# A change to a kernel

A Trainium2 kernel in raw Bass. Each change is traced through the code before it is run; then its result is given, and at the end why.

## The inputs

From the reference program:

~~~python
kernel_name = 'mk_perceiver_d2_seqx_r4_526a19'
~~~

The reference program's inputs, by name, type and shape:

~~~text
x: float32 [16, 64, 256]
ctx_1024: float32 [16, 256, 256]
fside_BxSxS2_0: float32 [16, 64, 256]
mask_BxSxS2_ik1: int32 [16, 64, 256]
L0_xattn_wq_k: float32 [256, 256]
L0_xattn_wq_b: float32 [256]
L0_xattn_wk_k: float32 [256, 256]
L0_xattn_wk_b: float32 [256]
L0_xattn_wv_k: float32 [256, 256]
L0_xattn_wv_b: float32 [256]
L0_xattn_wo_k: float32 [256, 256]
L0_xattn_wo_b: float32 [256]
L0_attn_Wq: float32 [256, 256]
L0_attn_bq: float32 [256]
L0_attn_Wk: float32 [256, 256]
L0_attn_bk: float32 [256]
L0_attn_Wv: float32 [256, 256]
L0_attn_bv: float32 [256]
L0_attn_Wr: float32 [256, 512]
L0_attn_br: float32 [512]
L0_attn_Wo: float32 [256, 256]
L0_attn_bo: float32 [256]
L0_ffn_gate_w: float32 [8, 256]
L0_ffn_gate_b: float32 [8]
L0_ffn_expert_w: float32 [8, 256, 256]
L0_ffn_expert_b: float32 [8, 256]
L1_xattn_W_q: float32 [256, 256]
L1_xattn_b_q: float32 [256]
L1_xattn_W_k: float32 [256, 256]
L1_xattn_b_k: float32 [256]
L1_xattn_W_v: float32 [256, 256]
L1_xattn_b_v: float32 [256]
L1_xattn_W_o: float32 [256, 256]
L1_xattn_b_o: float32 [256]
L1_attn_a_params: float32 [128]
L1_attn_B_w: float32 [256, 256]
L1_attn_C_w: float32 [256, 256]
L1_attn_D: float32 [256]
L1_ffn_norm1_w: float32 [256]
L1_ffn_Wq: float32 [256, 256]
L1_ffn_Wk: float32 [256, 64]
L1_ffn_Wv: float32 [256, 64]
L1_ffn_Wo: float32 [256, 256]
L1_ffn_norm2_w: float32 [256]
L1_ffn_router_w: float32 [256, 8]
L1_ffn_router_b: float32 [8]
L1_ffn_W1: float32 [8, 256, 1024]
L1_ffn_b1: float32 [8, 1024]
L1_ffn_W2: float32 [8, 256, 1024]
L1_ffn_b2: float32 [8, 1024]
L1_ffn_W3: float32 [8, 1024, 256]
L1_ffn_b3: float32 [8, 256]
~~~

## The kernel

This version passes the check below. Parts that the changes do not touch are left out, as marked.

~~~python
from contextlib import ExitStack
import numpy as np
import concourse.bass as bass
from concourse import mybir
F32 = mybir.dt.float32
F16 = mybir.dt.float16
I32 = mybir.dt.int32
U32 = mybir.dt.uint32
ALU = mybir.AluOpType
ACT = mybir.ActivationFunctionType
AX = mybir.AxisListType
P = 128
SEQS, SEQ, D = 16, 64, 256
KEYS = 256
TOKENS = SEQS * SEQ
TILES = TOKENS // P
DC = D // P
HEADS, DH = 16, 16
PAIRS = HEADS // 2
ROT = 32
EXPERTS = 8
FF = 1024
# ... lines 23 to 30 stand in the diff
AHEAD = 8
# ... lines 32 to 34 left out
INNER_STEPS = TILES + 4
# ... lines 36 to 42 stand in the diff
    "xa1": {"wq": 512, "wk": 512, "wv": 512, "wo": 512, "bq": 2, "bk": 2, "bv": D, "bo": D},
# ... lines 44 to 50 stand in the diff
    def __init__(self, sem, base):
        self.sem, self.base = sem, base
def hold(eng, signal, n):
    if isinstance(n, int) and n <= 0:
        return
    eng.wait_ge(signal.sem, n + (signal.base + CREDIT))
# ... lines 57 to 67 left out
def live(k, lag, n):
    return 0 <= k - lag < n if isinstance(k, int) else True
class Chain:
    def __init__(self, eng, sem):
        self.eng, self.sem, self.n = eng, sem, 0
    def link(self, ins):
        ins.then_inc(self.sem, 1)
        self.n += 1
        self.eng.wait_ge(self.sem, self.n)
    def mark(self, ins):
        ins.then_inc(self.sem, 1)
        self.n += 1
    def join(self):
        self.eng.wait_ge(self.sem, self.n)
# ... lines 82 to 86 left out
def build(nc, t):
    ctx = ExitStack()
    with ctx:
        def sb(name, cols, dt=F32):
            return ctx.enter_context(nc.sbuf_tensor(name, [P, cols], dt))
# ... lines 92 to 98 stand in the diff
            if pack in STAGED:
                whole = arena[:, taken:taken + cols]
# ... lines 101 to 104 left out
            at = 0
# ... lines 106 to 110 left out
        ident = W["const"]["ident"]
        x = sb("x", TILES * D)
        xn_all = sb("xn_all", TILES * D)
        xt_all = sb("xt_all", DC * TOKENS)
        XT = xt_all[:, :].rearrange("p (c n) -> p c n", c=DC)
        xn = sb("xn", D)
# ... lines 117 to 119 left out
        rstd = sb("rstd", 1)
# ... lines 121 to 123 left out
        probs = sb("probs", 2 * PAIRS * KEYS)
        pt = sb("pt", 2 * PAIRS * 2 * P)
# ... lines 126 to 128 left out
        neg = sb("neg", 2 * KEYS)
        kbuf = sb("kbuf", 4 * 1024, F16)
        vbuf = sb("vbuf", 4 * 512, F16)
        qbuf = sb("qbuf", 4 * 2048, F16)
        def k_part(part, s):
            return kbuf[:, (2 * part + s) * 1024:(2 * part + s + 1) * 1024]
        def v_part(part, s):
            return vbuf[:, (2 * part + s) * 512:(2 * part + s + 1) * 512]
# ... lines 137 to 145 left out
        obuf = sb("obuf", 2 * 2 * P)
# ... lines 147 to 149 left out
        acc = scratch[:, 0:2 * DC * P]
# ... lines 151 to 157 stand in the diff
        topi = sb("topi", TILES * 8, U32)
        topf = sb("topf", TILES * 8)
        hot = sb("hot", TILES * EXPERTS)
        hot2 = sb("hot2", TILES * EXPERTS)
# ... lines 162 to 168 stand in the diff
        lam = sb("lam", 8)
# ... lines 170 to 177 left out
        vsum = rot
# ... lines 179 to 207 stand in the diff
            for name, count in counts.items():
                if name not in shared:
                    shared[name] = [sem(name), 0]
                out[name] = Signal(*shared[name])
                shared[name][1] += count
            return out
        def each(count, names):
            return {name: count for name in names.split()}
# ... lines 216 to 221 left out
        inner_counts = {
            **each(TILES, "qk_projected qk_copied v_projected v_summed scored maxima exped p_scaled pv_done o_normed "
                          "projected resid"), **each(2 * TILES, "p_turned pt_copied"), **rows_turned}
        G = {
# ... lines 226 to 230 left out
            "xa1": signals({**cross_counts, "maxima": 2 * SEQS, "kept": TILES}),
# ... lines 232 to 238 stand in the diff
        load_sems = {name: sem(f"loaded_{name}") for name in loads}
        loaded = {a: (load_sems[name], 16 * len(of)) for name, of in loads.items() for a in of}
        ctx_loaded = [sem(f"ctx_loaded{s}") for s in range(2)]
# ... lines 242 to 256 stand in the diff
        dve_chain, pool_chain = sem("dve_chain"), sem("pool_chain")
        dve_passed, pool_passed, act_passed, sp_passed = (sem(e + "_passed") for e in ("dve", "pool", "act", "sp"))
        made = sem("made")
# ... lines 260 to 263 left out
        def tile(ap, h):
            return ap[:, bass.ts(h, D)]
        XA = ["xa0", "xa1"]
# ... lines 267 to 276 stand in the diff
                sp.sem_inc(counter, CREDIT)
            sp.dma_start(x[:, :], t["x"]).then_inc(loaded["x"][0], 16)
            for name in ("const", "xa0", "sa", "ffn", "four", "ssm"):
                sp.dma_start(W[name]["whole"], t[name]).then_inc(loaded[name][0], 16)
            def load_context(st, b, s):
                hold(sp, G[st]["v_projected"], b - 1)
                sp.sem_inc(sp_passed, 1)
                c = ctx_t[:, s * DC * KEYS:(s + 1) * DC * KEYS]
                src = t["ctx"][bass.ds(b, 1), :, :].rearrange("b p n -> (b p) n")
                sp.dma_start(c, src).then_inc(ctx_loaded[s], 16)
# ... lines 287 to 297 left out
            if "xa0" in RUN:
# ... lines 299 to 302 left out
                        load_mask(k - 1, 1 - s)
# ... lines 304 to 366 stand in the diff
            sp.wait_ge(stored, 16 * TILES)
        @block.tensor
        def _(pe):
# ... lines 370 to 381 left out
            def split_product(dst, a, b, first=True, final=True):
                pe.matmul(dst, a[0], b[0], start=first, stop=False)
                pe.matmul(dst, a[0], b[1], start=False, stop=False)
                return pe.matmul(dst, a[1], b[0], start=False, stop=final)
# ... lines 386 to 520 left out
            def inner(st):
# ... lines 522 to 614 left out
                def turn(i):
# ... lines 616 to 623 stand in the diff
                        values(k - 1)
# ... lines 625 to 719 left out
                    last.then_inc(g["summed"].sem, 1)
# ... lines 721 to 767 left out
            for i in range(TILES):
                if i >= 2:
                    pe.wait_ge(prep_dve, 8 + i - 1)
# ... lines 771 to 822 stand in the diff
                hold(act, g["o_turned"], h + 1)
# ... lines 824 to 829 left out
                   .then_inc(g["xt"].sem, 1)
            skewed(act, TILES, 0, lambda k, s, h: copy_turned(G["ln"], k))
            def cross(st):
                g, w = G[st], W[st]
                act.wait_ge(*loaded[st])
                def copy_keys(b, s):
                    hold(act, g["k_projected"], b + 1)
                    for hf in range(2):
                        last = act.activation(k32[:, s * 512 + hf * KEYS:s * 512 + (hf + 1) * KEYS],
                                              AB[:, hf * KEYS:(hf + 1) * KEYS], ACT.Identity,
                                              bias=w["bk"][:, hf:hf + 1])
# ... lines 841 to 891 left out
            def inner(st, scale):
# ... lines 893 to 899 left out
                def exps(i, heads):
                    hold(act, g["maxima"], i + 1)
                    s = i % 2
                    for n in heads:
                        p = probs[:, s * 2048 + n * SEQ:s * 2048 + (n + 1) * SEQ]
                        o = (n // 4) * 512 + (n % 4) * SEQ
                        last = act.activation(p, p if st == "la" else S[:, o:o + SEQ], ACT.Exp, scale=scale,
                                              bias=mx[:, s * HEADS + n:s * HEADS + n + 1],
# ... lines 908 to 910 left out
                for k in range(INNER_STEPS):
                    if live(k, 4, TILES):
                        i = k - 4
# ... lines 914 to 922 stand in the diff
                        exps(k - 1, range(HEADS // 2))
                    if live(k, 3, TILES) and st == "la":
                        hold(act, g["resid"], k - 2)
                        hold(act, g["rstd"], k - 3)
                        act.activation(junk[:, :], tile(xn_all, k - 3), ACT.Square, scale=D ** -0.5,
                                       accum_out=mv[:, 0:1]).then_inc(g["squared"].sem, 1)
# ... lines 929 to 967 left out
            if "rope" in RUN:
                g = G["rope"]
                def step(k, s, h):
                    if live(k, 0, TILES):
                        hold(act, g["rstd"], k)
                        act.activation(junk[:, :], tile(xn_all, k), ACT.Square, scale=D ** -0.5,
                                       accum_out=mv[:, 0:1]).then_inc(g["squared"].sem, 1)
# ... lines 975 to 978 left out
            if "la" in RUN:
# ... lines 980 to 1010 stand in the diff
            for i, value in enumerate((-0.5, LN_EPS, RMS_EPS)):
                pool.memset(half[:, i:i + 1], value).then_inc(made, 1)
# ... lines 1013 to 1020 stand in the diff
                pool.tensor_tensor(out, var[:, :], half[:, 0:1], ALU.pow).then_inc(g[signal].sem, 1)
            def settle():
                pool.sem_inc(pool_passed, 1)
            def root_of_variance(g, h):
                inverse_root(g, h, 1, mv[:, 1:2], "stats", "rstd")
            def add_bias(g, h, bias, ready):
                hold(pool, ready, h + 1)
                pool.tensor_tensor(tile(x, h), tile(x, h), bias, ALU.add).then_inc(g["biased"].sem, 1)
            def ln_step(k, s, h):
# ... lines 1030 to 1051 stand in the diff
                def negate_mask(b, s, h):
# ... lines 1053 to 1055 left out
                    pool.tensor_scalar(neg[:, s * KEYS:(s + 1) * KEYS], mask_i[:, s * KEYS:(s + 1) * KEYS],
                                       1.0e9, -1.0e9, ALU.mult, ALU.add).then_inc(G["xa0"]["negated"].sem, 1)
# ... lines 1058 to 1063 left out
                def step(k, s, h):
# ... lines 1065 to 1073 left out
                    if st == "xa1" and live(k, 3, SEQS) and s == 0:
# ... lines 1075 to 1083 stand in the diff
                g, w, prev = G[st], W[st], G[PREV[st]]
                pool.wait_ge(*loaded[st])
                for k in range(INNER_STEPS):
# ... lines 1087 to 1089 left out
                    if live(k, 3, TILES):
                        if st == "sa":
                            root_of_variance(g, k - 3)
                        else:
# ... lines 1094 to 1111 stand in the diff
            if "sa" in RUN:
                inner("sa")
            if "ffn" in RUN:
# ... lines 1115 to 1121 left out
                while m < SEQ:
                    lo, hi = slice(0, m), slice(m, 2 * m)
# ... lines 1124 to 1142 left out
                pool.sem_inc(tables, 1)
                chain.restart()
# ... lines 1145 to 1152 stand in the diff
                cross("xa1")
# ... lines 1154 to 1166 left out
            if "rope" in RUN:
                def rope_step(k, s, h):
                    hold(pool, G["rope"]["roped"], k - 1)
                    inverse_root(G["rope"], k, 2, mv[:, 0:1], "squared", "rstd", rstd2[:, s:s + 1])
                    chain.restart()
# ... lines 1172 to 1184 stand in the diff
                for rank in range(2):
                    pool.indirect_dma_start(fetched[:, 2 * i + rank, :], None, y_rows[:, :],
# ... lines 1187 to 1189 left out
        def _(dve):
# ... lines 1191 to 1193 left out
            K = W["const"]
# ... lines 1195 to 1202 left out
                   .then_inc(g["normed"].sem, 1)
# ... lines 1204 to 1207 left out
                dve.tensor_tensor(tile(x, h), src, tile(x, h), ALU.add).then_inc(g["resid"].sem, 1)
# ... lines 1209 to 1303 left out
            def inner(st, scale):
# ... lines 1305 to 1352 left out
                        last.then_inc(g["shifted"].sem, 1)
# ... lines 1354 to 1383 left out
                for k in range(INNER_STEPS):
# ... lines 1385 to 1391 left out
                    if live(k, 3, TILES):
# ... lines 1393 to 1395 left out
                        else:
                            hold(dve, g["projected"], k - 2)
                            dve.tensor_tensor(tile(xn_all, k - 3), M[:, 256:512], tile(xn_all, k - 3), ALU.add)\
                               .then_inc(g["resid"].sem, 1)
                    if live(k, 0, TILES):
                        copy_queries_and_keys(k)
                    if live(k, 3, TILES):
                        hold(dve, g["turned"], k - 3)
                        if st == "sa":
# ... lines 1405 to 1412 stand in the diff
                        copy_turns(k)
                    chain.restart()
            def choose(bias, mm):
                dve.wait_ge(prep_mm, mm)
                dve.tensor_scalar(gateT[0:8, :], S[0:8, 0:TOKENS], bias[0:8, :], None, ALU.add).then_inc(prep_dve, 1)
# ... lines 1418 to 1540 left out
            chain.link(dve.tensor_tensor(by_tile(logit[:, :]), by_tile(S[:, 0:64]), tiles_of(w["router_b"]), ALU.add))
# ... lines 1542 to 1560 left out
            above, blocks_of, ends, starts = route[:, 128:192], route[:, 72:80], route[:, 80:88], route[:, 88:96]
            chain.link(dve.tensor_tensor(by_tile(above), S[:, 1024:1032].unsqueeze(2).broadcast_to([P, 8, 8]),
                                         tiles_of(K["steps"]), ALU.is_gt))
            chain.link(dve.tensor_reduce(blocks_of, by_tile(above), AX.X, ALU.add))
            chain.link(dve.tensor_tensor_scan(ends, ones[:, 0:8], blocks_of, 0.0, ALU.mult, ALU.add))
            chain.mark(dve.tensor_tensor(starts, ends, blocks_of, ALU.subtract))
            past = route[:, 192:384]
# ... lines 1568 to 1574 stand in the diff
            spots = route[:, 576:592].rearrange("p (t r) -> p t r", r=2)
            for rank, src in ((0, hot), (1, hot2)):
# ... lines 1577 to 1591 left out
            dve.tensor_copy(combT[0:8, :], AB[0:8, 0:TOKENS]).then_inc(prep_dve, 1)
            hold(dve, G["la"]["summed_up"], TILES)
            for i in range(TILES):
                dve.wait_ge(prep_mm, 8 + i)
# ... lines 1596 to 1621 stand in the diff
                xt = tile(x, i)
                chain.link(dve.scalar_tensor_tensor(out=xt, in0=fetched[:, 2 * i, :], scalar=weights[:, 1, i:i + 1],
                                                    in1=xt, op0=ALU.mult, op1=ALU.add))
                dve.scalar_tensor_tensor(out=xt, in0=fetched[:, 2 * i + 1, :], scalar=weights[:, 0, i:i + 1],
                                         in1=xt, op0=ALU.mult, op1=ALU.add).then_inc(finished, 1)
# ... lines 1627 to 1632 left out
def padded(a):
    out = np.zeros((P, a.shape[1]), a.dtype)
    out[:a.shape[0]] = a
    return out
def by_parity(wo):
    return wo.reshape(PAIRS, 2, DH, D).transpose(0, 2, 1, 3).reshape(P, 2, D)
def constants():
# ... lines 1640 to 1645 left out
    c["par_s"] = np.where(p[:, None] < 2 * DH, par, rot_par)
# ... lines 1647 to 1652 stand in the diff
    half = D // 2
# ... lines 1654 to 1675 left out
def lay_out(v):
# ... lines 1677 to 1706 left out
    wk = f["Wk"].reshape(D, 4, DH)[:, groups].reshape(D, D)
# ... lines 1708 to 1730 stand in the diff
    import concourse.bacc as bacc
# ... lines 1732 to 1738 left out
~~~

## The check

Each version is built for the chip and then run in the instruction-level simulator with its race detector on. The run must end, and the outputs must be finite and agree with the reference within bounds. A version can fail by a data race, a semaphore race, a deadlock, NaN or inf, wrong values, a read of memory that it has not written, or a refusal by the build. The simulator fills memory that was never written with NaN and refuses most reads of bytes that still belong to an earlier tile.

## Change 1, to the kernel above

~~~diff
--- before.py
+++ after.py
@@ -23,8 +23,7 @@
 FT = FF // P
 CHUNK = 512
 CHUNKS = TOKENS // CHUNK
-PIECE = 512
-PIECES = DC * 2 * FF // PIECE + FT * D // PIECE
+EXPERT = DC * 2 * FF + FT * D
 BLOCK = 128
 BLOCKS = (2 * TOKENS + EXPERTS * (BLOCK - 1)) // BLOCK
 RING = 3
@@ -36,7 +35,7 @@
 SA_SCALE, LA_SCALE = (DH + ROT) ** -0.5, DH ** -0.5
 PACKS = {
     "const": {"ident": P, "par_x": 2, "par_s": 2, "par_o": 32, "iota": 24, "causal": SEQ, "tri": P, "cos": P, "sin": P,
-              "before": P, "steps": 8},
+              "before": P, "steps": 8, "lane": 1},
     "xa0": {"wq": 512, "wk": 512, "wv": 512, "wo": 512, "bq": 2, "bk": 2, "bv": D, "bo": D},
     "sa": {"wq": 512, "wk": 512, "wr": 1024, "wv": 512, "wo": 512, "bq": 4, "bk": 2, "br": 4, "bv": D, "bo": D},
     "ffn": {"gate_w": 16, "gate_b": 1, "we": 4096, "be": 16},
@@ -44,7 +43,7 @@
     "ssm": {"bw": 512, "ct": 512, "a": 1, "d": D},
     "four": {"fwd": 512, "inv": 512, "sines": P},
     "la": {"wq": 512, "wk": 512, "wv": 512, "wo": 512, "norm1": D, "norm2": D},
-    "moe": {"router_w": 16, "router_b": 8, "b3": D},
+    "moe": {"router_w": 16, "router_b": 8, "b3": D, "b12": 512},
 }
 STAGED = ("xa0", "sa", "ffn", "xa1", "ssm", "four", "la")
 class Signal:
@@ -92,7 +91,7 @@
         def sem(name):
             return ctx.enter_context(nc.semaphore(name))
         W = {}
-        arena = sb("arena", RING * PIECES * PIECE)
+        arena = sb("arena", RING * EXPERT)
         taken = 0
         for pack, fields in PACKS.items():
             cols = sum(fields.values())
@@ -151,7 +150,6 @@
         relu = scratch[:, 512:1024]
         spread, turned_r = scratch[:, 768:1024], obuf
         blocks, keys, turns = q32, k32[:, 0:256], k32[:, 512:1024]
-        qsplit = sb("qsplit", 512, F16)
         counts = sb("counts", EXPERTS)
         bec = sb("bec", 2 * EXPERTS)
         top = sb("top", TILES * 8)
@@ -162,7 +160,6 @@
         logit = sb("logit", TILES * EXPERTS)
         gateT = sb("gateT", TOKENS)
         ones = sb("ones", P)
-        half_ident = sb("half_ident", P, F16)
         two = sb("two", 1)
         wb = sb("wb", DC * D)
         cg = sb("cg", DC * D)
@@ -179,29 +176,29 @@
         comb = sb("comb", TILES * EXPERTS)
         combT = gateT
         wgt = sb("wgt", TILES * 4)
-        ring = [arena[:, i * PIECES * PIECE:(i + 1) * PIECES * PIECE].bitcast(F16).rearrange("p (j n) -> p j n", j=PIECES)
-                for i in range(RING)]
-        piece_in = sb("piece_in", 2 * PIECE)
-        piece_out = sb("piece_out", 4 * PIECE, F16)
-        row_parts = [probs[:, o:o + 1024].bitcast(F16) for o in (1024, 3072)]
+        ring = [arena[:, i * EXPERT:(i + 1) * EXPERT] for i in range(RING)]
+        zeros = sb("zeros", D)
+        kept_rows = [probs[:, (1024, 3072)[i % 2] + (i // 2) * D:(1024, 3072)[i % 2] + (i // 2 + 1) * D] for i in range(TILES)]
         slots, owner = neg[:, 64:64 + 2 * TILES].bitcast(U32), neg[:, 0:24].bitcast(I32)
-        block_rows = qbuf[:, 4096:4096 + AHEAD * 2 * D].rearrange("p (s n) -> p s n", s=AHEAD)
-        block_bias = kbuf[:, :].bitcast(F32)[:, 0:RING * 2 * FT].rearrange("p (s n) -> p s n", s=RING)
-        block_x = qbuf[:, 2048:2048 + 2 * 512].rearrange("p (s n) -> p s n", s=2)
+        place_of, ends_of = neg[:, 24:48].bitcast(I32), neg[:, 48:56].bitcast(I32)
+        block_rows = qbuf[:, 4096:4096 + AHEAD * 2 * D].bitcast(F32).rearrange("p (s n) -> p s n", s=AHEAD)
+        block_x = qbuf[:, 2048:2048 + 2 * 2 * D].bitcast(F32).rearrange("p (s n) -> p s n", s=2)
         gated = ctx_t
-        product = probs[:, 0:FT * BLOCK]
-        hid = pt[:, :].bitcast(F16)[:, 0:4 * FT * BLOCK].rearrange("p (s a n) -> p s a n", s=2, a=2)
+        hidden_rows = probs[:, 0:2 * FF].rearrange("p (s n) -> p s n", s=2)
+        hidden_cols = pt[:, 0:2 * FF].rearrange("p (s n) -> p s n", s=2)
+        choice = obuf[:, :].rearrange("p (s n) -> p s n", s=4)
         block_out = vbuf[:, :].bitcast(F32)[:, 0:2 * D].rearrange("p (s n) -> p s n", s=2)
         fetched = pt[:, :].rearrange("p (s n) -> p s n", n=D)
         route = kbuf[:, :].bitcast(F32)[:, 64:704]
+        owners = route[:, 96:120]
         ps = ctx.enter_context(nc.psum_tensor("ps", [P, 8 * 512], F32))
         S = ps[:, 0:2048]
         AB = ps[:, 2048:3072]
         M = ps[:, 3072:3584]
         C = ps[:, 3584:4096]
         sums = [ps[:, o:o + D] for o in (3072, 3584)]
-        turned_rows = [ps[:, o:o + 256].bitcast(F16) for o in (3072, 3584)]
-        block_sums = [ps[:, o:o + D] for o in (2048, 2560)]
+        turned_rows = [M[:, i * D:(i + 1) * D] for i in range(2)]
+        block_sums = [C[:, i * D:(i + 1) * D] for i in range(2)]
         shared = {}
         def signals(counts):
             out = {}
@@ -232,7 +229,8 @@
             "ssm": signals(each(TILES, "x_copied v_projected rotated summed modulated projected biased resid stats "
                                        "rstd normed")),
             "rope": signals(each(TILES, "squared rstd roped turned xt")),
-            "la": signals({**inner_counts, **each(TILES, "shifted squared summed_up row_hi row_lo")}),
+            "la": signals({**inner_counts, **each(TILES, "shifted squared summed_up")}),
+            "blocks": signals({"summed": BLOCKS}),
         }
         loads = {"first": ["x", "const"], "xa0": ["xa0"], "sa": ["sa"], "ffn": ["ffn"], "ssm": ["four", "ssm"],
                  "late": ["xa1", "la", "moe"]}
@@ -242,15 +240,14 @@
         mask_loaded = [sem(f"mask_loaded{s}") for s in range(2)]
         def ctx_count(st, h):
             return 16 * (h + 1) + (16 * (SEQS // 2) if st == "xa1" else 0)
-        piece_loaded = [sem(f"piece_loaded{s}") for s in range(2)]
-        piece_stored = [sem(f"piece_stored{s}") for s in range(2)]
-        piece_hi, piece_split = sem("piece_hi"), sem("piece_split")
         routed, placed, ranked, scattered = sem("routed"), sem("placed"), sem("ranked"), sem("scattered")
         weights_in = [sem(f"weights_in{s}") for s in range(RING)]
+        weights_ready = sem("weights_ready")
         rows_in = [sem(f"rows_in{s}") for s in range(AHEAD)]
         rows_turned_, x_taken, hidden_done, silued, gated_done = (
             sem(n) for n in ("block_turned", "block_x", "block_hidden", "block_silu", "block_gated"))
-        hid_hi, hid_done, summed, out_taken = (sem(n) for n in ("hid_hi", "hid_done", "block_summed", "block_taken"))
+        chosen_, h_turned, ht_act, ht_dve, out_taken = (
+            sem(n) for n in ("block_chosen", "block_h_turned", "block_ht_act", "block_ht_dve", "block_taken"))
         out_stored = [sem(f"out_stored{s}") for s in range(2)]
         fetch_done = [sem(f"fetch_done{s}") for s in range(TILES)]
         finished, cleared = sem("finished"), sem("cleared")
@@ -267,10 +264,7 @@
         PREV = {"xa0": "ln", "sa": "xa0", "ffn": "sa", "xa1": "ffn", "ssm": "xa1", "rope": "ssm", "la": "rope"}
         ORDER = ["ln", "xa0", "sa", "ffn", "xa1", "ssm", "rope", "la", "moe"]
         RUN = ORDER
-        XA1_PIECES = 2 * INNER_STEPS + 2 * (TILES + 1)
-        LA_PIECES = XA1_PIECES + 2 * (SEQS + 4)
-        LA_EXTRA = EXPERTS * PIECES - LA_PIECES - INNER_STEPS
-        w_parts, x_rows, y_rows = t["w_parts"], t["x_rows"], t["y_rows"]
+        x_rows, y_rows = t["x_rows"], t["y_rows"]
         @block.sync
         def _(sp):
             for counter, _ in shared.values():
@@ -304,63 +298,32 @@
                 skewed(sp, SEQS, 1, load_step)
             for name in ("xa1", "la", "moe"):
                 sp.dma_start(W[name]["whole"], t[name]).then_inc(loaded[name][0], 16)
-            def load_piece(c):
-                if c < EXPERTS * PIECES:
-                    if c >= 2:
-                        sp.wait_ge(piece_split, c - 1)
-                    sp.dma_start(piece_in[:, (c % 2) * PIECE:(c % 2 + 1) * PIECE], t["w"][c, :, :])\
-                      .then_inc(piece_loaded[c % 2], 16)
-            def pass_piece(c):
-                sp.wait_ge(piece_split, c + 1)
-                sp.dma_start(w_parts[c, :, :], piece_out[:, (c % 2) * 2 * PIECE:(c % 2 + 1) * 2 * PIECE])\
-                  .then_inc(piece_stored[c % 2], 16)
-                load_piece(c + 2)
+            def load_expert(e):
+                sp.dma_start(ring[e % RING], t["w"][e, :, :]).then_inc(weights_in[e % RING], 16)
             hold(sp, G["xa0"]["v_projected"], SEQS)
             load_context("xa1", 0, 0)
             load_context("xa1", 1, 1)
-            sp.wait_ge(made, 6)
+            sp.wait_ge(made, 5)
             sp.dma_start(x_rows.rearrange("(b p) n -> p b n", p=BLOCK),
-                         piece_out[:, 0:2 * D].unsqueeze(1).broadcast_to([BLOCK, BLOCKS, 2 * D])).then_inc(cleared, 16)
-            load_piece(0)
-            load_piece(1)
-            for c in range(XA1_PIECES):
-                pass_piece(c)
-            for k in range(SEQS + 4):
-                pass_piece(XA1_PIECES + 2 * k)
-                pass_piece(XA1_PIECES + 2 * k + 1)
-                if k + 2 < SEQS:
-                    load_context("xa1", k + 2, k % 2)
-            for c in range(LA_PIECES, EXPERTS * PIECES):
-                pass_piece(c)
-            for s in range(2):
-                sp.wait_ge(piece_stored[s], 16 * EXPERTS * PIECES // 2)
+                         zeros[:, :].unsqueeze(1).broadcast_to([BLOCK, BLOCKS, D])).then_inc(cleared, 16)
+            for k in range(2, SEQS):
+                load_context("xa1", k, k % 2)
+            hold(sp, G["xa1"]["resid"], TILES)
+            load_expert(0)
+            load_expert(1)
+            hold(sp, G["la"]["xt"], TILES)
+            load_expert(2)
+            for e in range(RING):
+                sp.wait_ge(weights_in[e], 16)
+                sp.sem_inc(weights_ready, 1)
             sp.wait_ge(routed, 2)
-            def load_weights(b):
-                e = sp.value_load(owner[0:1, b:b + 1], min_val=0, max_val=EXPERTS - 1)
-                src = w_parts[bass.ds(e * PIECES, PIECES), :, :].rearrange("j p n -> p j n")
-                sp.dma_start(ring[b % RING], src).then_inc(weights_in[b % RING], 16)
-                bias = t["b12"][bass.ds(e, 1), :, :].rearrange("e p n -> (e p) n")
-                sp.dma_start(block_bias[:, b % RING, :], bias).then_inc(weights_in[b % RING], 16)
-            def load_rows(b):
-                sp.dma_start(block_rows[:, b % AHEAD, :], x_rows[b * BLOCK:(b + 1) * BLOCK, :])\
-                  .then_inc(rows_in[b % AHEAD], 16)
-            hold(sp, G["la"]["resid"], TILES)
-            for b in range(RING - 1):
-                load_weights(b)
-            sp.wait_ge(scattered, 16 * 2 * TILES)
-            for b in range(AHEAD):
-                load_rows(b)
-            load_weights(RING - 1)
-            for b in range(BLOCKS):
-                sp.wait_ge(summed, b + 1)
-                if b + RING < BLOCKS:
-                    load_weights(b + RING)
-                if b + AHEAD < BLOCKS:
-                    sp.wait_ge(rows_turned_, b + 1)
-                    load_rows(b + AHEAD)
-                sp.wait_ge(out_taken, b + 1)
-                sp.dma_start(y_rows[b * BLOCK:(b + 1) * BLOCK, :], block_out[:, b % 2, :])\
-                  .then_inc(out_stored[b % 2], 16)
+            for e in range(RING, EXPERTS):
+                before = sp.value_load(ends_of[0:1, e - RING:e - RING + 1], min_val=0, max_val=BLOCKS)
+                hold(sp, G["blocks"]["summed"], before)
+                sp.sem_inc(sp_passed, 1)
+                load_expert(e)
+                sp.wait_ge(weights_in[e % RING], 16 * (e // RING + 1))
+                sp.sem_inc(weights_ready, 1)
             for i in range(TILES):
                 sp.wait_ge(finished, i + 1)
                 sp.dma_start(t["out"][:, i * D:(i + 1) * D], x[:, i * D:(i + 1) * D]).then_inc(stored, 16)
@@ -616,8 +579,9 @@
                     hold(pe, g["normed"], i + 1)
                     hold(pe, g["xt"], i)
                     hold(pe, g["o_normed"], at_most(i + 2, TILES))
+                    rows_of = xn if st == "sa" else kept_rows[i]
                     for c in range(DC):
-                        last = pe.transpose(C[:, 256 + c * P:256 + (c + 1) * P], xn[:, c * P:(c + 1) * P], ident)
+                        last = pe.transpose(C[:, 256 + c * P:256 + (c + 1) * P], rows_of[:, c * P:(c + 1) * P], ident)
                     last.then_inc(g["turned"].sem, 1)
                 for k in range(INNER_STEPS):
                     if live(k, 1, TILES):
@@ -771,52 +735,67 @@
                 pe.matmul(sums[i % 2], combT[0:8, i * P:(i + 1) * P], w["b3"][0:8, :],
                           start=True, stop=True).then_inc(prep_mm, 1)
             pe.wait_ge(prep_dve, 8 + TILES)
-            ident16 = half_ident[:, :]
             def turn_block(b):
                 pe.wait_ge(rows_in[b % AHEAD], 16 * (b // AHEAD + 1))
-                if b >= 2:
-                    pe.wait_ge(x_taken, b - 1)
-                for q in range(4):
-                    last = pe.transpose(turned_rows[b % 2][:, q * P:(q + 1) * P],
-                                        block_rows[:, b % AHEAD, q * P:(q + 1) * P], ident16)
+                if b >= 1:
+                    pe.wait_ge(x_taken, b)
+                for k in range(DC):
+                    last = pe.transpose(turned_rows[b % 2][:, k * P:(k + 1) * P],
+                                        block_rows[:, b % AHEAD, k * P:(k + 1) * P], ident)
                 last.then_inc(rows_turned_, 1)
-            def hidden(b):
-                pe.wait_ge(weights_in[b % RING], 32 * (b // RING + 1))
+            def find_weights(b):
+                e = pe.value_load(owner[0:1, b:b + 1], min_val=0, max_val=EXPERTS - 1)
+                at = pe.value_load(place_of[0:1, b:b + 1], min_val=0, max_val=(RING - 1) * EXPERT)
+                return e, arena[:, bass.ds(at, EXPERT)]
+            def hidden(b, e, weights):
+                pe.wait_ge(chosen_, b + 1)
+                if b >= 1:
+                    pe.wait_ge(silued, 2 * b)
+                    pe.wait_ge(gated_done, 2 * b)
+                for j in range(4):
+                    r = slice(32 * j, 32 * j + 32)
+                    pe.matmul(S[:, j * 512:(j + 1) * 512], choice[r, b % 2, :], w["b12"][r, :],
+                              start=True, stop=False, skip_group_check=True)
                 pe.wait_ge(x_taken, b + 1)
-                xt = [[block_x[:, b % 2, (2 * part + k) * P:(2 * part + k + 1) * P] for k in range(DC)]
-                      for part in range(2)]
+                pe.wait_ge(weights_ready, e + 1)
+                for j in range(4):
+                    for k in range(DC):
+                        o = (j * 2 + k) * 512
+                        last = pe.matmul(S[:, j * 512:(j + 1) * 512], block_x[:, b % 2, k * P:(k + 1) * P],
+                                         weights[:, o:o + 512], start=False, stop=k == DC - 1, skip_group_check=True)
+                    if j % 2 == 1:
+                        last.then_inc(hidden_done, 1)
+            def turn_hidden(b):
                 for hf in range(2):
+                    pe.wait_ge(gated_done, 2 * b + hf + 1)
                     if b >= 1:
-                        pe.wait_ge(gated_done, FT * (b - 1) + 4 * (hf + 1))
-                    for f in range(4):
-                        for side in range(2):
-                            o = (2 * hf + side) * 512 + f * P
-                            col = side * FF + (4 * hf + f) * P
-                            for k in range(DC):
-                                j, at = k * 4 + col // PIECE, col % PIECE
-                                wt = [ring[b % RING][:, j, part * PIECE + at:part * PIECE + at + P] for part in range(2)]
-                                last = split_product(S[:, o:o + BLOCK], wt, [xt[part][k] for part in range(2)],
-                                                     k == 0, k == DC - 1)
-                    last.then_inc(hidden_done, 1)
-            def down(b):
-                pe.wait_ge(hid_done, 2 * (b + 1))
-                if b >= 2:
-                    pe.wait_ge(out_taken, b - 1)
+                        pe.wait_ge((ht_act, ht_dve)[hf], b)
+                    for f in range(4 * hf, 4 * hf + 4):
+                        last = pe.transpose(AB[:, f * P:(f + 1) * P], hidden_rows[:, b % 2, f * P:(f + 1) * P], ident)
+                    last.then_inc(h_turned, 1)
+            def down(b, weights):
+                pe.wait_ge(ht_act, b + 1)
+                pe.wait_ge(ht_dve, b + 1)
+                if b >= 1:
+                    pe.wait_ge(out_taken, b)
                 for f in range(FT):
-                    j, at = 8 + f // 2, (f % 2) * D
-                    wd = [ring[b % RING][:, j, part * PIECE + at:part * PIECE + at + D] for part in range(2)]
-                    h = [hid[:, b % 2, part, f * BLOCK:(f + 1) * BLOCK] for part in range(2)]
-                    last = split_product(block_sums[b % 2], h, wd, f == 0, f == FT - 1)
-                last.then_inc(summed, 1)
-            pe.wait_ge(made, 5)
+                    o = 4096 + f * D
+                    last = pe.matmul(block_sums[b % 2], hidden_cols[:, b % 2, f * P:(f + 1) * P], weights[:, o:o + D],
+                                     start=f == 0, stop=f == FT - 1)
+                last.then_inc(G["blocks"]["summed"].sem, 1)
+            pe.wait_ge(routed, 2)
             turn_block(0)
-            for b in range(BLOCKS + 1):
+            held = {}
+            for b in range(BLOCKS + 2):
                 if b + 1 < BLOCKS:
                     turn_block(b + 1)
                 if b < BLOCKS:
-                    hidden(b)
-                if b >= 1:
-                    down(b - 1)
+                    held[b] = find_weights(b)
+                    hidden(b, *held[b])
+                if 1 <= b <= BLOCKS:
+                    turn_hidden(b - 1)
+                if b >= 2:
+                    down(b - 2, held[b - 2][1])
         @block.scalar
         def _(act):
             def copy_outputs(g, h):
@@ -914,9 +893,6 @@
                         hold(act, g["turned"], i + 1)
                         act.activation(XT[:, :, i * P:(i + 1) * P], C[:, 256:512].rearrange("p (c n) -> p c n", c=DC),
                                        ACT.Copy).then_inc(g["xt"].sem, 1)
-                        if st == "la":
-                            act.activation(row_parts[i % 2][:, (i // 2) * 2 * D:(i // 2) * 2 * D + D], xn[:, :], ACT.Copy)\
-                               .then_inc(g["row_hi"].sem, 1)
                     if live(k, 2, TILES):
                         copy_probs(k - 2)
                     if live(k, 1, TILES):
@@ -980,31 +956,45 @@
                 inner("la", LA_SCALE)
             act.wait_ge(routed, 1)
             act.activation(wgt[:, 8:16], wgt[:, 0:8], ACT.Exp).then_inc(prep_act, 1)
+            def load_rows(b):
+                act.dma_start(block_rows[:, b % AHEAD, :], x_rows[b * BLOCK:(b + 1) * BLOCK, :])\
+                   .then_inc(rows_in[b % AHEAD], 16)
             def take_rows(b):
                 act.wait_ge(rows_turned_, b + 1)
                 if b >= 2:
                     act.wait_ge(hidden_done, 2 * b - 2)
-                order = block_x[:, b % 2, :]
-                act.activation(order, turned_rows[b % 2][:, :], ACT.Copy).then_inc(x_taken, 1)
+                act.activation(block_x[:, b % 2, :], turned_rows[b % 2], ACT.Copy).then_inc(x_taken, 1)
+                if b + AHEAD < BLOCKS:
+                    load_rows(b + AHEAD)
             def take_sums(b):
-                act.wait_ge(summed, b + 1)
+                hold(act, G["blocks"]["summed"], b + 1)
                 if b >= 2:
                     act.wait_ge(out_stored[b % 2], 16 * (b // 2))
                 act.activation(block_out[:, b % 2, :], block_sums[b % 2], ACT.Copy).then_inc(out_taken, 1)
+                act.wait_ge(out_taken, b + 1)
+                act.dma_start(y_rows[b * BLOCK:(b + 1) * BLOCK, :], block_out[:, b % 2, :])\
+                   .then_inc(out_stored[b % 2], 16)
+            act.wait_ge(scattered, 16 * 2 * TILES)
+            for b in range(AHEAD):
+                load_rows(b)
             take_rows(0)
-            for b in range(BLOCKS + 1):
+            for b in range(BLOCKS + 2):
                 if b + 1 < BLOCKS:
                     take_rows(b + 1)
                 if b < BLOCKS:
-                    act.wait_ge(weights_in[b % RING], 32 * (b // RING + 1))
-                    for f in range(FT):
-                        if f % 4 == 0:
-                            act.wait_ge(hidden_done, 2 * b + f // 4 + 1)
-                        act.activation(gated[:, f * BLOCK:(f + 1) * BLOCK],
-                                       S[:, (f // 4) * 1024 + (f % 4) * P:(f // 4) * 1024 + (f % 4 + 1) * P], ACT.Silu,
-                                       bias=block_bias[:, b % RING, f:f + 1]).then_inc(silued, 1)
-                if b >= 1:
-                    take_sums(b - 1)
+                    act.wait_ge(hidden_done, 2 * b + 1)
+                    for hf in range(2):
+                        if b >= 1:
+                            act.wait_ge(gated_done, 2 * b - 1 + hf)
+                        r = slice(hf * 512, (hf + 1) * 512)
+                        act.activation(gated[:, r], S[:, r], ACT.Silu).then_inc(silued, 1)
+                if 1 <= b <= BLOCKS:
+                    act.wait_ge(h_turned, 2 * b - 1)
+                    if b >= 3:
+                        hold(act, G["blocks"]["summed"], b - 2)
+                    act.activation(hidden_cols[:, (b - 1) % 2, 0:512], AB[:, 0:512], ACT.Copy).then_inc(ht_act, 1)
+                if b >= 2:
+                    take_sums(b - 2)
         @block.gpsimd
         def _(pool):
             chain = Chain(pool, pool_chain)
@@ -1013,8 +1003,7 @@
             pool.memset(ones[:, :], 1.0).then_inc(made, 1)
             pool.wait_ge(made, 4)
             pool.wait_ge(*loaded["const"])
-            pool.tensor_copy(half_ident[:, :], ident).then_inc(made, 1)
-            pool.memset(piece_out[:, 0:2 * PIECE], 0.0).then_inc(made, 1)
+            pool.memset(zeros[:, :], 0.0).then_inc(made, 1)
             def inverse_root(g, h, eps, source, waited, signal, out=rstd[:, :]):
                 hold(pool, g[waited], h + 1)
                 chain.link(pool.tensor_tensor(var[:, :], source, half[:, eps:eps + 1], ALU.add))
@@ -1030,22 +1019,6 @@
                 root_of_variance(G["ln"], k)
                 chain.restart()
             skewed(pool, TILES, 0, ln_step)
-            def split_piece(s, n):
-                pool.wait_ge(piece_loaded[s], 16 * (n + 1))
-                pool.sem_inc(pool_passed, 1)
-                if not isinstance(n, int) or n > 0:
-                    pool.wait_ge(piece_stored[s], 16 * n)
-                    pool.sem_inc(pool_passed, 1)
-                both = piece_out[:, s * 2 * PIECE:(s + 1) * 2 * PIECE]
-                if s == 0 and isinstance(n, int) and n == 0:
-                    pool.wait_ge(cleared, 16)
-                src = piece_in[:, s * PIECE:(s + 1) * PIECE]
-                chain.link(pool.tensor_copy(both[:, 0:PIECE], src))
-                pool.tensor_tensor(both[:, PIECE:], src, both[:, 0:PIECE], ALU.subtract).then_inc(piece_split, 1)
-            def split_values(g, i, s, cols):
-                hold(pool, g["v_hi"], i + 1)
-                pool.tensor_tensor(v_part(1, s)[:, 0:cols], vsum[:, 0:cols], v_part(0, s)[:, 0:cols], ALU.subtract)\
-                    .then_inc(g["v_lo"].sem, 1)
             def cross(st):
                 g, w, prev = G[st], W[st], G[PREV[st]]
                 pool.wait_ge(*loaded[st])
@@ -1075,9 +1048,6 @@
                         hold(pool, g["normed"], h - 1)
                         settle()
                         pool.tensor_copy(tile(xn_all, h - 2), xn[:, :]).then_inc(g["kept"].sem, 1)
-                    if st == "xa1":
-                        for j in range(2):
-                            split_piece(j, k + XA1_PIECES // 2)
                     chain.restart()
                 skewed(pool, SEQS, 4, step)
             def inner(st):
@@ -1094,18 +1064,6 @@
                             inverse_root(g, k - 3, 2, mv[:, 0:1], "squared", "rstd")
                             pool.tensor_tensor(tile(x, k - 3), tile(x, k - 3), tile(xn_all, k - 3), ALU.add)\
                                 .then_inc(g["summed_up"].sem, 1)
-                    if live(k, 4, TILES) and st == "la":
-                        i = k - 4
-                        hold(pool, g["row_hi"], i + 1)
-                        own = row_parts[i % 2][:, (i // 2) * 2 * D:(i // 2 + 1) * 2 * D]
-                        pool.tensor_tensor(own[:, D:], xn[:, :], own[:, 0:D], ALU.subtract).then_inc(g["row_lo"].sem, 1)
-                    if st == "sa":
-                        pieces = range(2 * k, 2 * k + 2)
-                    else:
-                        first = LA_PIECES + k + min(k, LA_EXTRA)
-                        pieces = range(first, first + 1 + (k < LA_EXTRA))
-                    for c in pieces:
-                        split_piece(c % 2, c // 2)
                     chain.restart()
             if "xa0" in RUN:
                 cross("xa0")
@@ -1145,8 +1103,6 @@
                 def ffn_step(k, s, h):
                     if live(k, 1, TILES):
                         root_of_variance(G["ffn"], k - 1)
-                    for j in range(2):
-                        split_piece(j, k + INNER_STEPS)
                     chain.restart()
                 skewed(pool, TILES, 1, ffn_step)
             if "xa1" in RUN:
@@ -1172,13 +1128,13 @@
                 skewed(pool, TILES, 0, rope_step)
             if "la" in RUN:
                 inner("la")
-            hold(pool, G["la"]["row_lo"], TILES)
+            hold(pool, G["la"]["normed"], TILES)
             pool.wait_ge(cleared, 16)
             pool.wait_ge(routed, 3)
             for i in range(TILES):
                 for rank in range(2):
                     pool.indirect_dma_start(x_rows[:, :], bass.IndirectOffsetOnAxis(ap=slots[:, 2 * i + rank:2 * i + rank + 1], axis=0),
-                                            row_parts[i % 2][:, i // 2 * 2 * D:(i // 2 + 1) * 2 * D], None).then_inc(scattered, 16)
+                                            kept_rows[i], None).then_inc(scattered, 16)
             for s in range(2):
                 pool.wait_ge(out_stored[s], 16 * ((BLOCKS + 1 - s) // 2))
             for i in range(TILES):
@@ -1405,8 +1361,7 @@
                             normalise(g, k - 3, xn[:, :])
                         else:
                             hold(dve, g["rstd"], k - 2)
-                            hold(dve, g["row_lo"], k - 3)
-                            dve.scalar_tensor_tensor(out=xn[:, :], in0=tile(xn_all, k - 3), scalar=rstd[:, :],
+                            dve.scalar_tensor_tensor(out=kept_rows[k - 3], in0=tile(xn_all, k - 3), scalar=rstd[:, :],
                                                      in1=w["norm2"], op0=ALU.mult, op1=ALU.mult)\
                                .then_inc(g["normed"].sem, 1)
                     if live(k, 0, TILES) and st == "sa":
@@ -1568,7 +1523,15 @@
             chain.link(dve.tensor_tensor(by_tile(past), ends.unsqueeze(1).broadcast_to([P, 24, 8]),
                                          K["iota"].unsqueeze(2).broadcast_to([P, 24, 8]), ALU.is_le))
             chain.link(dve.tensor_reduce(route[:, 96:120], by_tile(past), AX.X, ALU.add))
-            dve.tensor_scalar(owner[:, :], route[:, 96:120], float(EXPERTS - 1), None, ALU.min).then_inc(routed, 1)
+            third = route[:, 592:616]
+            chain.link(dve.tensor_scalar(owners, owners, float(EXPERTS - 1), None, ALU.min))
+            chain.mark(dve.tensor_copy(owner[:, :], owners))
+            chain.mark(dve.tensor_copy(ends_of[:, :], ends))
+            chain.link(dve.tensor_scalar(third, owners, float(RING), float(-RING * EXPERT), ALU.is_ge, ALU.mult))
+            chain.link(dve.scalar_tensor_tensor(out=third, in0=owners, scalar=float(EXPERT), in1=third, op0=ALU.mult, op1=ALU.add))
+            chain.mark(dve.tensor_scalar(route[:, 616:640], owners, float(2 * RING), float(-RING * EXPERT), ALU.is_ge, ALU.mult))
+            chain.join()
+            dve.tensor_tensor(place_of[:, :], third, route[:, 616:640], ALU.add).then_inc(routed, 1)
             place = route[:, 384:448]
             chain.link(dve.scalar_tensor_tensor(out=by_tile(place), in0=tiles_of(starts), scalar=float(BLOCK),
                                                 in1=by_tile(S[:, 512:576]), op0=ALU.mult, op1=ALU.add))
@@ -1596,26 +1559,29 @@
                 dve.tensor_tensor(tile(x, i), sums[i % 2], tile(x, i), ALU.add).then_inc(prep_dve, 1)
             dve.wait_ge(prep_dve, 8 + TILES)
             chain.restart()
-            for b in range(BLOCKS):
-                dve.wait_ge(weights_in[b % RING], 32 * (b // RING + 1))
-                hi, lo = hid[:, b % 2, 0, :], hid[:, b % 2, 1, :]
+            def choose_biases(b):
                 if b >= 2:
-                    dve.wait_ge(summed, b - 1)
-                for hf in range(2):
-                    if b >= 1:
-                        dve.wait_ge(hid_done, 2 * b - 1 + hf)
-                    for f in range(4 * hf, 4 * hf + 4):
-                        dve.wait_ge(silued, FT * b + f + 1)
-                        dve.scalar_tensor_tensor(out=product[:, f * BLOCK:(f + 1) * BLOCK],
-                                                 in0=S[:, hf * 1024 + 512 + (f % 4) * P:hf * 1024 + 512 + (f % 4 + 1) * P],
-                                                 scalar=block_bias[:, b % RING, FT + f:FT + f + 1],
-                                                 in1=gated[:, f * BLOCK:(f + 1) * BLOCK],
-                                                 op0=ALU.add, op1=ALU.mult).then_inc(gated_done, 1)
-                    r = slice(hf * 512, (hf + 1) * 512)
-                    dve.wait_ge(gated_done, FT * b + 4 * (hf + 1))
-                    dve.tensor_copy(hi[:, r], product[:, r]).then_inc(hid_hi, 1)
-                    dve.wait_ge(hid_hi, 2 * b + hf + 1)
-                    dve.tensor_tensor(lo[:, r], product[:, r], hi[:, r], ALU.subtract).then_inc(hid_done, 1)
+                    dve.wait_ge(hidden_done, 2 * b - 2)
+                dve.tensor_scalar(choice[:, b % 2, :], owners[:, b:b + 1].broadcast_to([P, P]), K["lane"], None,
+                                  ALU.is_equal).then_inc(chosen_, 1)
+            choose_biases(0)
+            for b in range(BLOCKS + 1):
+                if b + 1 < BLOCKS:
+                    choose_biases(b + 1)
+                if b < BLOCKS:
+                    dve.wait_ge(hidden_done, 2 * b + 2)
+                    for hf in range(2):
+                        dve.wait_ge(silued, 2 * b + hf + 1)
+                        if b >= 2:
+                            dve.wait_ge(h_turned, 2 * b - 3 + hf)
+                        r = slice(hf * 512, (hf + 1) * 512)
+                        dve.tensor_tensor(hidden_rows[:, b % 2, r], S[:, 1024 + hf * 512:1024 + (hf + 1) * 512], gated[:, r],
+                                          ALU.mult).then_inc(gated_done, 1)
+                if b >= 1:
+                    dve.wait_ge(h_turned, 2 * b)
+                    if b >= 3:
+                        hold(dve, G["blocks"]["summed"], b - 2)
+                    dve.tensor_copy(hidden_cols[:, (b - 1) % 2, 512:1024], AB[:, 512:1024]).then_inc(ht_dve, 1)
             weights = wgt[:, 16:32].rearrange("p (r t) -> p r t", r=2)
             for i in range(TILES):
                 dve.wait_ge(fetch_done[i], 32)
@@ -1647,6 +1613,7 @@
     c["iota"] = np.tile(np.arange(24), (P, 1))
     c["steps"] = np.tile(BLOCK * np.arange(8), (P, 1))
     c["before"] = p[:, None] < p[None, :]
+    c["lane"] = p[:, None] % 32
     c["causal"] = np.where(np.arange(SEQ)[None, :] > (p % SEQ)[:, None], -1.0e9, 0.0)
     same = p[:, None] // SEQ == p[None, :] // SEQ
     c["tri"] = same & (p[:, None] <= p[None, :])
@@ -1708,23 +1675,20 @@
     wv = f["Wv"].reshape(D, 4, DH)[:, groups].reshape(D, D)
     out["la"] = pack("la", {"wq": channels_first(f["Wq"]), "wk": channels_first(wk), "wv": channels_first(wv),
                             "wo": channels_first(f["Wo"]), "norm1": rows(f["norm1_w"]), "norm2": rows(f["norm2_w"])})
+    biases = np.zeros((4, 32, 512), np.float32)
+    biases[:, 0:EXPERTS] = np.concatenate([f["b1"], f["b2"]], axis=1).reshape(EXPERTS, 4, 512).transpose(1, 0, 2)
     out["moe"] = pack("moe", {"router_w": channels_first(f["router_w"]), "router_b": rows(f["router_b"]),
-                              "b3": padded(f["b3"])})
-    def feature_columns(b):
-        return b.reshape(EXPERTS, FT, P).transpose(0, 2, 1)
-    out["b12"] = np.concatenate([feature_columns(f["b1"]), feature_columns(f["b2"])], axis=2)
-    both = np.concatenate([f["W1"], f["W2"]], axis=2).reshape(EXPERTS, DC, P, 4, PIECE).transpose(0, 1, 3, 2, 4)
-    w3 = f["W3"].reshape(EXPERTS, FT // 2, 2, P, D).transpose(0, 1, 3, 2, 4)
-    out["w"] = np.concatenate([both.reshape(EXPERTS, 8, P, PIECE), w3.reshape(EXPERTS, 4, P, PIECE)], axis=1)\
-        .reshape(EXPERTS * PIECES, P, PIECE)
+                              "b3": padded(f["b3"]), "b12": biases})
+    both = np.concatenate([f["W1"], f["W2"]], axis=2).reshape(EXPERTS, DC, P, 4, 512).transpose(0, 2, 3, 1, 4)
+    w3 = f["W3"].reshape(EXPERTS, FT, P, D).transpose(0, 2, 1, 3)
+    out["w"] = np.concatenate([both.reshape(EXPERTS, P, -1), w3.reshape(EXPERTS, P, -1)], axis=2)
     return {n: np.ascontiguousarray(a) for n, a in out.items()}
 def program(nc, arrays):
     t = {}
     for name, a in arrays.items():
         t[name] = nc.dram_tensor(f"in_{name}", a.shape, mybir.dt.from_np(a.dtype), kind="ExternalInput").ap()
     t["out"] = nc.dram_tensor("out_x", (P, TILES * D), F32, kind="ExternalOutput").ap()
-    t["w_parts"] = nc.dram_tensor("w_parts", (EXPERTS * PIECES, P, 2 * PIECE), F16).ap()
-    t["x_rows"] = nc.dram_tensor("x_rows", (BLOCKS * BLOCK, 2 * D), F16).ap()
+    t["x_rows"] = nc.dram_tensor("x_rows", (BLOCKS * BLOCK, D), F32).ap()
     t["y_rows"] = nc.dram_tensor("y_rows", (BLOCKS * BLOCK, D), F32).ap()
     build(nc, t)
 def kernel(**inputs):
~~~

### Trace

1. The diff, hunk by hunk.
- Constants: `EXPERT` replaces `PIECE`/`PIECES`. `lane` joins const, `b12` joins moe.
- Arena: `RING * EXPERT` columns.
- Buffers: `qsplit`, `half_ident`, `piece_in`, `piece_out` go. `zeros` comes. `kept_rows`, `place_of`, `ends_of`, `hidden_rows`, `hidden_cols`, `choice`, `owners` alias `probs`, `neg`, `pt`, `obuf`, `route`. PSUM views move to banks M and C.
- Signals: `row_hi`/`row_lo` go. `G["blocks"]["summed"]` and `weights_ready` come.
- SP: the piece pipeline is replaced by eight expert loads, row traffic moves to ACT.
- PE, ACT, DVE: new block loops. Pool: splits removed, float32 scatter.
- DVE routing: `place_of`, `ends_of`. Host: `w`, `b12`, `lane`.

2. Space. EXPERT = 2*2*1024 + 8*256 = 6144. The old slot was 12*512 = 6144, so the arena is unchanged. Bytes per partition removed are 1024+256+4096+4096; added are 1024 (`zeros`), 2048 (`b12`), 4 (`lane`). The total shrinks.

3. Do expert loads overwrite staged weights in use? Offsets: xa0 0, sa 2564, ffn 6158, xa1 10287, ssm 12851, four 14132, la 15284 to 17844. Experts 0 and 1 fill 0 to 12288, touching xa0, sa, ffn and the xa1 matrices, after `hold(sp, G["xa1"]["resid"], TILES)`. The xa1 biases start at 12335, outside. Expert 2 fills 12288 to 18432 after `hold(sp, G["la"]["xt"], TILES)`. The eighth `xt` follows the eighth `turned`, which follows the eighth `normed`, the reader of `norm2`; la's projections precede that. Closed.

4. Clearing. `made` gets 3 from the constants, 1 from `ones`, 1 from `zeros`; `sp.wait_ge(made, 5)` covers `zeros`. The broadcast source is [128, 23, 256], and the destination has 23*128 rows of 256. Pool waits `cleared` before the scatter. Context loads for k = 2..15 keep their `v_projected` hold of k-1, which is the block before in the same slot. Closed.

5. Kept rows. Tile i uses 1024 or 3072 plus (i//2)*256, the upper half of each 2048 span of `probs`. The printed `exps` reaches only s*2048 + 1023. Each tile has its own rows, so dropping `row_lo` opens no overwrite among them. Could Pool rewrite `rstd` for tile i while DVE reads it for i-1? Pool waits `squared` i+1, ACT waits `resid` i+1, and DVE issues `resid` of i after `normed` of i-1. The Trainium skill's VectorE page has each op start after the previous pipe empties, and the queue is strict FIFO. Closed.

6. Routing. `owners` is clamped by a link, then copied to `owner`; `ends` is copied to `ends_of`. `third` = -18432 for owners >= 3, plus owners*6144; the last term subtracts 18432 for owners >= 6. Owner 2 gives 12288, owner 3 gives 0, owner 7 gives 43008-36864 = 6144. All are exact in float32 and stay within 12288. `chain.join()` precedes the `routed` increment, so value 2 covers all three tables. Neg columns 0:24, 24:48, 48:56 and 64:80 are disjoint. `route` has 640 columns; the new scratch ends at 640. `owners` at 96:120 lies outside the later printed writes at 192 and above. Lines between 1577 and 1591 are left out.

7. Expert loads. Slot e%3 is reloaded after `summed` reaches `ends[e-3]`, when every block of expert e-3 has finished `down`. `weights_ready` is raised only after the full count: 16 for the first load, 32 for expert 3, 48 for expert 6. SP waits for each load before issuing the next from e = 3, so no two loads share a pending semaphore. PE's `weights_ready >= e + 1` is therefore safe. `summed` is shared by name, with `blocks` entered last, and its printed increments are all on PE, apart from SP's one `CREDIT` at the start.

8. Can PE hold itself up? `hidden(b)` precedes `down(b - 2)` and, an iteration later, `down(b - 1)`. If block b needs expert e while b-1 or b-2 belongs to expert e-3, the load waits for a `down` not yet issued. That needs experts e-2 and e-1 to have at most one block together, hence one empty expert. With 2048 assignments over eight experts the mean is two blocks each, so this is possible only for a very skewed router. It remains a small data-dependent risk.

9. Bias matmuls. `choice` is DVE's comparison of the owner with p%32, and row e of group j holds `b1|b2` columns j*512 on. K=32 row tiles start at partitions 0, 32, 64, 96, which the Trainium skill's TensorE page lists as valid starts. Each writes its own bank j, avoiding the PSUM page's warning on row tiles in one bank. `start=True` covers all four quadrants, and later matmuls add with `start=False`. Weight offset (j*2+k)*512 agrees with the host transpose (E,P,4,DC,512); the `W3` part is 4096+f*256. Whether `pack` flattens the (4,32,512) array to 128 rows is decided in left-out lines.

10. Block counts. At b = 0, PE raises `hidden_done` to 1 and 2; ACT waits 1 and DVE waits 2. At b = 5:
- PE waits `silued` 10 and `gated_done` 10, so block 4 is out of banks 0..3.
- ACT overwrites `gated` halves after `gated_done` 9 and 10.
- DVE overwrites `hidden_rows` slot 1 after `h_turned` 7 and 8, the halves of block 3.
- `hidden_cols` for block 4 waits `summed` 3, the end of block 2.
- `choice` for block 6 waits `hidden_done` 10, the end of block 4.

At the end, PE and ACT run to b = 24, finishing block 22; DVE runs to 23, turning block 22. The counts meet.

11. Banks. `turn_block(b)` waits `x_taken` b before reusing bank M. `down(b)` waits `out_taken` b before reusing bank C. AB's two banks wait on `ht_act` and `ht_dve` separately, and ACT and DVE read different ones. The first writes follow `prep_dve` 8+TILES. Closed.

12. Cycle among engines, apart from step 8. ACT's `take_sums(b-2)` needs `down(b-2)`, which needs the turns of block b-2, made by ACT and DVE in iteration b-1. `hidden(b)` needs DVE's `choose_biases(b)`, issued in iteration b-1 before its turn copy. No edge goes forward. Closed.

13. Rows. ACT waits `scattered` 256 before loading. Slot reuse waits `rows_turned_`; 8 slots of 256 float32 fill qbuf's upper half. `block_x` slot b%2 waits `hidden_done` 2b-2. `hidden_rows` slot 1 overlaps kept rows, but its first write comes after the `scattered` wait, through rows and matmuls. Output stores wait `out_taken` first, and Pool still waits 12 and 11 stores. Closed.

14. Operands. Partition access stays in dim 0; DVE's multiply takes one PSUM input; float32 transposes use `ident`. `arena[:, bass.ds(at, EXPERT)]` is bounded at 18432.

15. Weighing. No printed line produces a certain fault. The remaining risks are the skewed-router hang, the flattening in `pack`, and builder rules on partition 96. The riskiest access is PE's read of a ring slot at a run-time address, closed by `pe.wait_ge(weights_ready, e + 1)` with SP's hold on `ends_of`. The forecast is that it passes.

Verdict before the run: it passes the check (chance of passing: 73 in 100).

### Result

The version passed the check. It also gave the right result on a Trainium2 chip.

## Why change 1 passed

A near version failed with a data race:

~~~text
PsumBankConflict: PSUM bank conflict (core 0): Activation READ(ps) and the earlier PE WRITE(ps) both use PSUM bank 6, partitions 0-31, and nothing orders them: the earlier instruction is PE instruction #3349 and engine Activation is only synchronized with PE instructions through #3347.
Prior Instruction I-3583 :  PE Matmult out=[dt.float32@ps_set+3456:[[4096, 128], [1, 128]]] in=[dt.float32@pack_const_set:[[773, 128], [1, 128]], dt.float32@qbuf_set+2432:[[4096, 128], [1, 128]]] start_tensor_calc=True stop_tensor_calc=True is_transpose=True tile_size=(128, 128) tile_position=(0, 0)  update:S[block_turned]++1
[cut]
~~~

From that version to this one:

~~~diff
--- before.py
+++ after.py
@@ -738,6 +738,6 @@
             def turn_block(b):
                 pe.wait_ge(rows_in[b % AHEAD], 16 * (b // AHEAD + 1))
-                if b >= 2:
-                    pe.wait_ge(x_taken, b - 1)
+                if b >= 1:
+                    pe.wait_ge(x_taken, b)
                 for k in range(DC):
                     last = pe.transpose(turned_rows[b % 2][:, k * P:(k + 1) * P],
@@ -777,6 +777,6 @@
                 pe.wait_ge(ht_act, b + 1)
                 pe.wait_ge(ht_dve, b + 1)
-                if b >= 2:
-                    pe.wait_ge(out_taken, b - 1)
+                if b >= 1:
+                    pe.wait_ge(out_taken, b)
                 for f in range(FT):
                     o = 4096 + f * D
~~~

Both halves of `turned_rows` now lie in bank M (columns 3072 to 3583, bank 6) and both halves of `block_sums` in bank C (bank 7). Alternating halves no longer means alternating banks. The kernel before the change put each pair in two banks, at 3072 and 3584 and at 2048 and 2560, so waiting only for block b-2 was enough there.

This version waits for the block just before: `pe.wait_ge(x_taken, b)` in `turn_block` and `pe.wait_ge(out_taken, b)` in `down`, both from b = 1. PE thus writes a bank only after ACT has copied the other half out.

In the near version the first wait was `if b >= 2:` with `x_taken, b - 1`. Its message names the PE transpose at `ps_set+3456` = 3072 + 256 + 128, the second chunk of `turned_rows[1]`. Its input at `qbuf_set+2432` is row slot 1, so the block is likely 1. The reader is likely ACT's copy of block 0, ordered only through #3347. The second hunk closes the same gap in bank 7, which no message names (not run alone).

The rule comes from the message and the Trainium skill's PSUM page: two engines must not touch one bank and quadrant together, even at different columns.

The trace in hindsight. The forecast was right. Step 11 decided it: "`turn_block(b)` waits `x_taken` b before reusing bank M" and the matching `out_taken` line.

One step is false. Step 5 says the VectorE page "has each op start after the previous pipe empties"; the page adds that a next op that is not held starts earlier.

Steps 6 and 9 rested partly on left-out lines. The pass settles the flattening in `pack`, the partition-96 operands and, for the inputs tested, step 8's hang. No run with a router skewed enough to meet step 8's condition is shown, so that doubt stays. Step 15 ranked the ring read as riskiest, while the near version broke at the bank that step 11 closed.

To carry over. When a change moves two alternating PSUM buffers from separate banks into one, check that each write waits for the other engine's read of the other half, not only for the last use of its own half.
